# A change to a kernel

A Trainium2 kernel in raw Bass. Each change is traced through the code before it is run; then its result is given, and at the end why.

## The inputs

From the reference program:

~~~python
kernel_name = 'mk_gnn_preln_d4_gnn_r32_599a65'
~~~

The reference program's inputs, by name, type and shape:

~~~text
x: float32 [3125, 128]
src: int32 [50000]
dst: int32 [50000]
edge_attr_16: float32 [50000, 16]
edge_attr_20: float32 [50000, 20]
edge_attr_32: float32 [50000, 32]
edge_weight1: float32 [50000, 1]
L0_gnn_W_node: float32 [128, 128]
L0_gnn_fc1: float32 [32, 128]
L0_gnn_b1: float32 [128]
L0_gnn_fc2: float32 [128, 128]
L0_gnn_b2: float32 [128]
L0_gnn_fc3: float32 [128, 128]
L0_gnn_b3: float32 [128]
L0_gnn_W_sh: float32 [16, 128]
L0_gnn_aW1: float32 [160, 128]
L0_gnn_ab1: float32 [128]
L0_gnn_aW2: float32 [128, 128]
L0_gnn_ab2: float32 [128]
L0_gnn_aW3: float32 [128, 8]
L0_gnn_ab3: float32 [8]
L0_gnn_W_out: float32 [128, 128]
L1_gnn_W_ee: float32 [277, 128]
L1_gnn_b_ee: float32 [128]
L1_gnn_W_res: float32 [128, 128]
L1_gnn_b_res: float32 [128]
L1_gnn_Wq: float32 [3, 128, 384]
L1_gnn_bq: float32 [3, 384]
L1_gnn_Wk: float32 [3, 128, 384]
L1_gnn_bk: float32 [3, 384]
L1_gnn_Wv: float32 [3, 128, 384]
L1_gnn_bv: float32 [3, 384]
L1_gnn_We: float32 [3, 128, 384]
L1_gnn_be: float32 [3, 384]
L1_gnn_Ws: float32 [3, 128, 128]
L1_gnn_bs: float32 [3, 128]
L1_gnn_W_ctr: float32 [256, 128]
L1_gnn_b_ctr: float32 [128]
L2_gnn_W_self0: float32 [128, 128]
L2_gnn_W_neigh0: float32 [128, 128]
L2_gnn_b0: float32 [128]
L2_gnn_W_self1: float32 [128, 128]
L2_gnn_W_neigh1: float32 [128, 128]
L2_gnn_b1: float32 [128]
L3_gnn_W1: float32 [128, 256]
L3_gnn_b1: float32 [256]
L3_gnn_g1: float32 [256]
L3_gnn_be1: float32 [256]
L3_gnn_W2: float32 [256, 256]
L3_gnn_b2: float32 [256]
L3_gnn_g2: float32 [256]
L3_gnn_be2: float32 [256]
L3_gnn_W3: float32 [256, 128]
L3_gnn_b3: float32 [128]
L3_gnn_g3: float32 [128]
L3_gnn_be3: float32 [128]
~~~

## The kernel

This version passes the check below. Parts that the changes do not touch are left out, as marked.

~~~python
from contextlib import ExitStack, contextmanager
import concourse.bass as bass
from concourse import mybir
F32 = mybir.dt.float32
BF16 = mybir.dt.bfloat16
I32 = mybir.dt.int32
I16 = mybir.dt.int16
ALU = mybir.AluOpType
ACT = mybir.ActivationFunctionType
AX = mybir.AxisListType
RMAX = bass.bass_isa.ReduceOp.max
RADD = bass.bass_isa.ReduceOp.add
N, E, D, H = 3125, 50000, 128, 3
EA, SH, GEO, AH = 32, 16, 20, 8
WN = 42
NW = -(-N // WN)
NP = NW * WN
WH = WN * H
T = 6
S = 128 * T
V, HN, TH = 2, WN // 2, T // 2
HS, HW = S // V, HN * H
NV = NW * V
NH = V
BM, NB = 3 * WN, NW // 3
CE = 512
NCU, NWU = 4, 3
NC = NCU * -(-E // (NCU * CE))
EP = NC * CE
EW = max(EP, E + S) + 256
# ... lines 31 to 33 left out
GQ = max(q for q in range(1, 7) if EW % q == 0)
NCOL, NCH = 450, 7
WC, NWC = 5, 15
CW = WC * WN
GK = GEO + 1
SW = 2 * D + GK
QUERY_PARTS = (0, 0, 1, 0, 2, 1)
GEO_PARTS = (0, 1, 0, 2, 0, 1)
PAIRS = len(GEO_PARTS)
KS = PAIRS * GK
# ... lines 44 to 50 left out
class Steps:
    def __init__(self, sem, names, ahead=0):
        self.sem, self.per, self.ahead = sem, len(names), ahead
        self.at = {n: k + 1 for k, n in enumerate(names)}
    def of(self, turn, name):
        return (turn + self.ahead) * self.per + self.at[name]
    def prime(self, eng):
        eng.sem_inc(self.sem, self.ahead * self.per)
class Kit:
    def __init__(self, nc, dram, ctx):
        self.nc, self.dram, self.ctx = nc, dram, ctx
        self.old = []
        self.rows_in = [ctx.enter_context(nc.semaphore(f"rows_in{u}")) for u in range(5)]
        self.general_rows = [ctx.enter_context(nc.semaphore(f"general_rows{u}")) for u in range(8)]
        self.geo_out = ctx.enter_context(nc.semaphore("geo_out"))
        self.rows_base = [0] * 5
        self.ps = ctx.enter_context(nc.psum_tensor("ps", [128, 8, 512], F32))
    def keep(self, name, shape, dt=F32):
        return self.ctx.enter_context(self.nc.sbuf_tensor(name, shape, dt))
    @contextmanager
    def phase(self, name):
        nc = self.nc
        sems = ExitStack()
        used = []
        def sem(what):
            used.append(sems.enter_context(nc.semaphore(f"{name}_{what}")))
            return used[-1]
        with ExitStack() as bufs:
            def sb(what, shape, dt=F32):
                return bufs.enter_context(nc.sbuf_tensor(f"{name}_{what}", shape, dt))
# ... lines 81 to 89 left out
def bc(ap, shape):
    return ap.to_broadcast(shape)
def prepare(k):
    nc, d = k.nc, k.dram
    k.ident = k.keep("ident", [128, 128])
    k.far = k.keep("far", [128, 128], BF16)
    k.mean = k.keep("mean", [128, 128])
    k.centre = k.keep("centre", [128, 128])
    k.ones = k.keep("ones", [128, 128])
    k.iota_wn = k.keep("iota_wn", [128, WN])
    k.eps = k.keep("eps", [128, 1])
    k.xT = k.keep("xT", [128, NP])
# ... lines 102 to 104 left out
    k.nodes = k.keep("nodes", [BM, NC])
# ... lines 106 to 110 left out
    with k.phase("prep") as (sb, sem, block, hop):
# ... lines 112 to 118 left out
        first = sb("first", [128, 128])
# ... lines 120 to 122 left out
        piece = sb("piece", [128, 2])
# ... lines 124 to 126 left out
        rest = sb("rest", [128, 2])
        at = sb("at", [128, 2])
# ... lines 129 to 136 left out
        edge = sb("edge", [1, 2, NC], I32)
        edgef = sb("edgef", [1, 2, NC])
        low = sb("low", [1, NC])
        high = sb("high", [1, NC])
# ... lines 141 to 146 left out
        x_in, dst_in, made, spread, pe_sums, dve = (
            sem(n) for n in ("x_in", "dst_in", "made", "spread", "pe_sums", "dve"))
# ... lines 149 to 280 left out
def layer_norm(k, name, src, out, parts=1, relu=False, gain=None, shift=None, add=False):
# ... lines 282 to 284 left out
        sq = sb("sq", [128, 3, parts, NCOL])
        std = sb("std", [128, 2, NCOL])
        rec = sb("rec", [128, 2, NCOL])
        y = sb("y", [128, 2, parts, NCOL])
        z = sb("z", [128, 2, parts, NCOL])
        centred, squared, var_ok, std_ok, rec_ok, scaled, moved, stored, made = (
            sem(n) for n in ("centred", "squared", "var_ok", "std_ok", "rec_ok", "scaled", "moved", "stored", "made"))
# ... lines 292 to 295 left out
        def cols(c):
            return slice(c * NCOL, (c + 1) * NCOL)
# ... lines 298 to 300 left out
        def _(sp):
            k.clear_old(sp)
        @block.gpsimd
        def _(pool):
            if parts > 1:
                pool.memset(mean[:, :], 1.0 / (D * parts)).then_inc(made, 1)
                pool.memset(other[:, :], -1.0 / (D * parts)).then_inc(made, 1)
                pool.wait_ge(made, 2)
                pool.affine_select(out=own[:, :], in_=other[:, :], compare_op=ALU.not_equal, fill=1.0 - 1.0 / (D * parts),
                                   base=0, pattern=[[-1, 128]], channel_multiplier=1).then_inc(made, 1)
        @block.tensor
        def _(pe):
            def centre(c):
                if c >= XB:
                    pe.wait_ge(scaled, c - XB + 1)
                for p in range(parts):
                    for q in range(parts):
                        m = nc.tensor.matmul(k.ps[:, bank(c) + p, 0:NCOL], (own if p == q else other)[:, :], src[:, q, cols(c)],
                                             start=q == 0, stop=q == parts - 1)
                m.then_inc(centred, 1)
# ... lines 321 to 346 left out
            def deviation(c):
                act.wait_ge(var_ok, c + 1)
                if c >= 2:
                    act.wait_ge(rec_ok, c - 1)
                nc.scalar.activation(std[:, c % 2, :], k.ps[:, 6 + c % 2, 0:NCOL], ACT.Sqrt,
                                     bias=k.eps[:, 0:1]).then_inc(std_ok, 1)
# ... lines 353 to 412 left out
def node_rows(k, name, srcT, weights, width, stores, parts=None):
    nc = k.nc
    with k.phase(name) as (sb, sem, block, hop):
        rows = sb("rows", [BM, 4, width])
# ... lines 417 to 424 left out
            three, rest = sb("three", [BM, 4, 3, D], BF16), sb("rest", [BM, 2, D])
            split = Steps(sem("split"), ["HI", "REST", "MID", "LO"])
# ... lines 427 to 439 left out
                    sp.wait_ge(split.sem, split.of(b, "LO"))
# ... lines 441 to 447 left out
        def _(pool):
            if w is not None:
                pool.memset(w[:, :], 0.0).then_inc(w_zero, 1)
# ... lines 451 to 464 left out
        def _(act):
            for b in range(NB):
                act.wait_ge(made, b + 1)
                if b >= 4:
                    act.wait_ge(out[b % 4], 16 * ns * (b // 4))
                    if parts is not None:
                        act.wait_ge(split.sem, split.of(b - 4, "LO"))
                nc.scalar.activation(rows[:, b % 4, :], k.ps[0:BM, b % 4, 0:width], ACT.Copy).then_inc(copied, 1)
# ... lines 473 to 500 left out
        bias = sb("bias", [128, 4])
# ... lines 502 to 513 left out
        w_in, made = sem("w_in"), sem("made")
# ... lines 515 to 537 left out
        keyed = Steps(sem("keyed"), ["SRC", "DL", "NEAR", "OK1", "BLK", "OK", "RES", "KEY0", "KEY"], 1)
# ... lines 539 to 541 left out
        loads = [(fc1[:, :], d["fc1"]), (aw1e[EA:EW_, :], d["aW1"][D:D + EA, :]), (fc2[:, :], d["fc2"]), (fc3[:, :], d["fc3"]),
                 (aw2[:, :], d["aW2"]), (wsh[EW_:SHW, :], d["W_sh"]), (aw3[:, :], d["aW3"]), (bias[:, :], d["em_bias"]),
                 (b3[:, :], d["b3"].partition_broadcast(128)), (ab3[:, :], d["ab3"].partition_broadcast(128))]
        edges = d["sd"][0:EP, :].rearrange("(c p j) s -> c p (j s)", p=128, j=4)
# ... lines 546 to 696 left out
            def middle(c, u):
                b = u % 2
                pe.wait_ge(act_.sem, act_.of(c, "H1"))
                nc.tensor.matmul(k.ps[:, HB2, :], fc2[:, :], h1[:, b, :], start=True, stop=True).then_inc(early.sem, 1)
                pe.wait_ge(act_.sem, act_.of(c, "A1"))
                nc.tensor.matmul(k.ps[:, AB, :], aw2[:, :], a1[:, b, :], start=True, stop=True).then_inc(early.sem, 1)
# ... lines 703 to 782 left out
            def nodes(i):
                nc.vector.tensor_copy(node[:, :], k.nodes[:, bass.ds(U * i, U)]).then_inc(nodes_ok.sem, 1)
# ... lines 785 to 878 left out
        part, most, total, inv = (sb(n, [128, AH]) for n in ("part", "most", "total", "inv"))
# ... lines 880 to 888 left out
        def _(sp):
            k.clear_old(sp)
            sp.dma_start(dst[:, :].rearrange("p (c j) -> p c j", j=4),
                         d["dst"][0:EP].rearrange("(c p j) -> p c j", p=128, j=4)).then_inc(dst_in, 16)
            sp.wait_ge(dst_ok, 1)
            sp.wait_ge(dve, 7)
            sp.dma_start(d["pair"][0:EP, :].rearrange("(c p j) s -> p c (j s)", p=128, j=4),
                         pair[:, :, :].rearrange("p (c j) s -> p c (j s)", j=4)).then_inc(out, 16)
            sp.wait_ge(out, 16)
        @block.gpsimd
        def _(pool):
            pool.affine_select(out=last, in_=last, compare_op=ALU.is_ge, fill=-1e30,
                               base=(E - (NC - NCU) * CE) // 4 - 1, pattern=[[-CE // 4, NCU], [0, 4 * AH]], channel_multiplier=-1).then_inc(masked, 1)
            pool.wait_ge(dve, 1)
            pool.partition_all_reduce(most[:, :], part[:, :], 128, RMAX).then_inc(pooled, 1)
            pool.wait_ge(dve, 3)
            pool.partition_all_reduce(total[:, :], part2[:, :], 128, RADD).then_inc(pooled, 1)
        @block.scalar
        def _(act):
            act.wait_ge(dve, 2)
            nc.scalar.activation(flat, flat, ACT.Exp).then_inc(exped, 1)
            act.wait_ge(dst_in, 16)
            nc.scalar.activation(pair[:, :, 1], dst[:, :], ACT.Copy).then_inc(dst_ok, 1)
# ... lines 912 to 938 left out
        rows = sb("rows", [R, U, D])
# ... lines 940 to 962 left out
        def _(pool):
            pool.memset(base[:, :], 0.0).then_inc(made, 1)
            pool.memset(one[:, :], 1.0).then_inc(made, 1)
# ... lines 966 to 986 left out
                    dve.wait_ge(turned.sem, turned.of(w, "TURN"))
# ... lines 988 to 1044 left out
                act.wait_ge(turned.sem, turned.of(w - U, "TURN"))
# ... lines 1046 to 1059 left out
def dense(k, name, outT, terms, bias=None, relu=False, add=None, parts=1):
    nc = k.nc
    with k.phase(name) as (sb, sem, block, hop):
        loads = []
# ... lines 1064 to 1075 left out
        w_in, summed, moved, stored = (sem(n) for n in ("w_in", "summed", "moved", "stored"))
        tmp = sb("tmp", [128, 2, NCOL])
        @block.sync
        def _(sp):
            k.clear_old(sp)
            for to, src in loads:
                sp.dma_start(to, src).then_inc(w_in, 16)
        @block.tensor
        def _(pe):
            pe.wait_ge(w_in, 16 * len(loads))
            for n in range(NCH * parts):
                c, p = divmod(n, parts)
                if n >= 4:
                    pe.wait_ge(stored, n - 3)
                for q, (w, feat) in enumerate(prog[p]):
                    m = nc.tensor.matmul(k.ps[:, n % 4, 0:NCOL], w[:, :], feat[:, c * NCOL:(c + 1) * NCOL],
                                         start=q == 0, stop=q == len(prog[p]) - 1)
                m.then_inc(summed, 1)
        @block.vector
        def _(dve):
            dve.wait_ge(w_in, 16 * len(loads))
            for n in range(NCH * parts):
                c, p = divmod(n, parts)
                cols = slice(c * NCOL, (c + 1) * NCOL)
                dve.wait_ge(summed, n + 1)
                src = k.ps[:, n % 4, 0:NCOL]
                if bt is None:
                    if add is None:
                        nc.vector.tensor_copy(outT[:, p, cols], src).then_inc(stored, 1)
                    else:
                        nc.vector.tensor_tensor(outT[:, p, cols], add[:, cols], src, ALU.add).then_inc(stored, 1)
                elif add is not None:
                    nc.vector.scalar_tensor_tensor(outT[:, p, cols], src, bt[:, p:p + 1], add[:, cols], ALU.add,
                                                   ALU.add).then_inc(stored, 1)
                elif relu:
                    nc.vector.tensor_scalar(outT[:, p, cols], src, bt[:, p:p + 1], 0.0, ALU.add, ALU.max).then_inc(stored, 1)
# ... lines 1112 to 1168 stand in the diff
        wq = sb("wq", [D, H * D])
        wkT = sb("wkT", [D, H, D])
        we = sb("we", [D, H * D])
        w_eeT = sb("w_eeT", [D, 2 * D + GK + 1])
        hb = sb("hb", [D, 4, H])
        eg = sb("eg", [D, H, D + GK])
        q = sb("q", [D, U, H, CW])
        qt = sb("qt", [D, U, WC * V, 2, H, HN])
        rest = sb("rest", [GK, U, WC * V, H, HN])
        part = sb("part", [GK, U, 3, WC * V, H, HN], BF16)
        w_in, mixed, mixed_c = sem("w_in"), sem("mixed"), sem("mixed_c")
# ... lines 1180 to 1183 left out
        dve_ = Steps(sem("dve"), ["REST0", "REST1", "MID", "LO"], U)
        heads = (slice(0, 2), slice(2, 3))
        loads = [(wq[:, :], d["Wq"][l]), (wkT[:, :, :], d["WkT"][l].rearrange("(h c) i -> c h i", c=D)), (we[:, :], d["We"][l]),
# ... lines 1187 to 1192 left out
        def _(sp):
            k.clear_old(sp)
            for to, src in loads:
                sp.dma_start(to, src).then_inc(w_in, 16)
            for u in range(U):
                sp.sem_inc(out[u], outs)
            with sp.Fori(0, NWC // U) as i:
                for u in range(U):
                    c = U * i + u
                    sp.wait_ge(act_.sem, act_.of(c, f"QK{H - 1}"))
                    sp.dma_start(d[f"qt{l % 2}"][bass.ds(c * WC, WC), :, :, :].rearrange("w k t n -> k w (t n)"),
                                 qt[:, u, :, :, :, :].rearrange("k (w v) t h n -> k w (v t h n)", v=V)).then_inc(out[u], 16)
                    sp.wait_ge(dve_.sem, dve_.of(c, "LO"))
                    for n, t in enumerate(QUERY_PARTS):
                        sp.dma_start(d[f"qs{l % 2}"][bass.ds(c * WC, WC), n * GK:(n + 1) * GK, :].rearrange("w k n -> k w n"),
# ... lines 1208 to 1215 stand in the diff
            for h in range(H):
                nc.tensor.matmul(k.ps[:, h, 0:D + GK], we[:, h * D:(h + 1) * D], w_eeT[:, D:2 * D + GK],
                                 start=True, stop=True).then_inc(mixed, 1)
            pe.wait_ge(mixed_c, H)
            def first(c):
                cols = bass.ds(c * CW, CW)
                pe.wait_ge(act_q.sem, act_q.of(c - 1, f"Q{H - 1}"))
                for h in range(H):
                    m = nc.tensor.matmul(k.ps[:, h // 2, (h % 2) * CW:(h % 2 + 1) * CW], wq[:, h * D:(h + 1) * D],
                                         x[:, cols], start=True, stop=True)
                m.then_inc(pe_q, 1)
            def second(c, u):
                for h in range(H):
                    pe.wait_ge(act_q.sem, act_q.of(c, f"Q{h}"))
                    pe.wait_ge(act_.sem, act_.of(c - 1, f"QK{h}"))
                    nc.tensor.matmul(k.ps[:, 4 + h, 0:CW], wkT[:, h, :], q[:, u, h, :], start=True, stop=True)
# ... lines 1232 to 1249 left out
        def _(act):
# ... lines 1251 to 1253 left out
            def queries(c, u):
                act.wait_ge(pe_q, c + 1)
                for h in range(H):
                    nc.scalar.activation(q[:, u, h, :], k.ps[:, h // 2, (h % 2) * CW:(h % 2 + 1) * CW], ACT.Identity,
                                         bias=hb[:, 0, h:h + 1]).then_inc(act_q.sem, 1)
            def keys(c, u, i):
# ... lines 1260 to 1299 left out
def attention_windows(k, l, h0, x, outT):
# ... lines 1301 to 1304 left out
    M = 64 + HW
# ... lines 1306 to 1310 left out
    with k.phase(f"aw{l}") as (sb, sem, block, hop):
        src = sb("src", [128, U, T], I32)
        geoS = sb("geoS", [KS, U, S], BF16)
        qt = sb("qt", [D, U, V, 2, HW])
# ... lines 1315 to 1322 left out
        mx, neg, den, den3, inv = (sb(n, [M, U]) for n in ("mx", "neg", "den", "den3", "inv"))
        wv, we, ex = (sb(n, [D, H * D]) for n in ("wv", "we", "ex"))
        w_eeT = sb("w_eeT", [D, 2 * D + GK + 1])
        ws, wr, skip, eh = (sb(n, [D, D]) for n in ("ws", "wr", "skip", "eh"))
        eg = sb("eg", [GK, H * D])
        hb, bs = sb("hb", [D, 4, H]), sb("bs", [D, 4])
        bias, vb, vsum, vall = sb("bias", [D, 1]), sb("vb", [D, 1]), sb("vsum", [D, H]), sb("vall", [D, 1])
# ... lines 1330 to 1332 left out
        cleared, w_in, mixed, mixed_c = sem("cleared"), sem("w_in"), sem("mixed"), sem("mixed_c")
        if queries:
            wq, we2 = sb("wq", [D, H * D]), sb("we2", [D, H * D])
            wqT, kb, abc = sb("wqT", [D, H * D]), sb("kb", [D, H, D + D + GK]), sb("abc", [D, H, D + D + GK])
            hb2, ab = sb("hb2", [D, 4, H]), sb("ab", [D, H, 3])
            qt2 = sb("qt2", [D, WC * V, 2, H, HN])
            geo, rest = sb("geo", [GK, WC * V, H, HN]), sb("rest", [GK, WC * V, H, HN])
            part = sb("part", [GK, 3, WC * V, H, HN], BF16)
            rows = sb("rows", [CW // 2, 2, D])
            xs = sb("xs", [D, CW])
            w2_in, query_mixed, query_mixed_c = sem("w2_in"), sem("query_mixed"), sem("query_mixed_c")
            rows_out, qt_out, qs_out = sem("rows_out"), sem("qt_out"), sem("qs_out")
# ... lines 1345 to 1362 left out
        summed = Steps(sem("summed"), ["AG"], U)
# ... lines 1364 to 1374 left out
        FEATURES, SCORE, TURN, SUM = (0, 1, 0), (2, 3, 2, 3, 2), 4, 5
        TS, OUT, ROWS, QK, GEO_BANK = (7, 6, 7, 6, 7), 6, 7, (6, 6, 7), (7, 6)
# ... lines 1377 to 1414 left out
                sp.wait_ge(geo_ok.sem, geo_ok.of(c, "LO"))
# ... lines 1416 to 1524 left out
                    pe.wait_ge(out_ok.sem, out_ok.of(c - 1, "SUM"))
# ... lines 1526 to 1581 left out
                pe.wait_ge(out_ok.sem, out_ok.of(c, "X"))
# ... lines 1583 to 1679 left out
                act.wait_ge(soft.sem, soft.of(w, "NEG"))
# ... lines 1681 to 1702 left out
            def copy_keys(c, h):
                if h == 0:
                    act.wait_ge(qt_out, c * 16 + 16)
                act.wait_ge(queried.sem, queried.of(c, f"QK{h}"))
                for n in range(2):
                    nc.scalar.activation(qt2[:, :, n, h, :], k.ps[:, QK[h], n * CW:(n + 1) * CW].rearrange("p (w n) -> p w n", n=HN),
                                         ACT.Identity, bias=ab[:, h, n:n + 1]).then_inc(query_ok.sem, 1)
            def copy_geometry(c, n):
                if n == 0:
                    act.wait_ge(geo_ok.sem, geo_ok.of(c - 1, "REST"))
                act.wait_ge(queried.sem, queried.of(c, f"GEO{n}"))
                for q, h in enumerate((0, 1) if n == 0 else (2,)):
                    nc.scalar.activation(geo[:, :, h, :], k.ps[0:GK, GEO_BANK[n], q * CW:(q + 1) * CW].rearrange("p (w n) -> p w n", n=HN),
                                         ACT.Identity, bias=ab[0:GK, h, 2:3]).then_inc(query_ok.sem, 1)
# ... lines 1717 to 1915 left out
                    dve.wait_ge(geo_ok.sem, geo_ok.of(c, "LO"))
# ... lines 1917 to 1919 left out
                dve.wait_ge(out_ok.sem, out_ok.of(c, "X"))
        for u in range(U):
            k.rows_base[u] += NW // U * 16 * T
def general_outputs(k, l, h0, x, outT):
    nc, d = k.nc, k.dram
    U = 3
    with k.phase(f"go{l}") as (sb, sem, block, hop):
        wv = sb("wv", [D, H * D])
        we = sb("we", [D, H * D])
        w_eeT = sb("w_eeT", [D, 2 * D + GK + 1])
        ws = sb("ws", [D, D])
        wr = sb("wr", [D, D])
        hb = sb("hb", [D, 4, H])
        bs = sb("bs", [D, 4])
        bias = sb("bias", [D, 1])
# ... lines 1935 to 1943 left out
        w_in, mixed, mixed_c, deg_in = sem("w_in"), sem("mixed"), sem("mixed_c"), sem("deg_in")
# ... lines 1945 to 1949 left out
        loads = [(wv[:, :], d["Wv"][l]), (we[:, :], d["We"][l]), (w_eeT[:, :], d["W_eeT"]), (ws[:, :], d["Ws"][l]),
                 (wr[:, :], d["W_res"]), (hb[:, :, :], d["hb"][l]), (bs[:, :], d["bs"])]
# ... lines 1952 to 1991 left out
                pe.wait_ge(dve_.sem, dve_.of(c - (1 if u == 0 else 2), "Y"))
# ... lines 1993 to 2030 left out
        def _(dve):
# ... lines 2032 to 2052 left out
            with dve.Fori(0, NWC // U) as i:
                for u in range(U):
# ... lines 2055 to 2063 left out
                    dve.wait_ge(s, dve_.of(c, "Y"))
# ... lines 2065 to 2070 left out
            dve.wait_ge(s, dve_.of(NWC - 1, "RELU" if l else "OUT"))
@contextmanager
def only(k, fits):
    nc = k.nc
    before, k.old = k.old, []
    with nc.If(nc.values_load(k.fits[0:1, 0:1], min_val=0, max_val=1) == fits):
        yield
    used, sems = k.old
    both = ExitStack()
# ... lines 2080 to 2097 stand in the diff
            with only(k, 0):
                general_attention(k, l)
                general_outputs(k, l, h0[:, 0, :], now[:, 0, :], x[:, 0, :])
                if l < 2:
                    node_rows(k, f"lr{l + 1}", x[:, 0, :], None, D, [(d[f"lrows{l + 1}"][:, 0:D], 0, D)])
                    attention_queries(k, l + 1, x[:, 0, :])
                else:
                    dense(k, "ctr", k.xT[:, :].unsqueeze(1), [[(d["W_ctr"][0:D, :], h0[:, 0, :]), (d["W_ctr"][D:2 * D, :], x[:, 0, :])]],
                          bias=d["b_ctr"], add=k.xT[:, :])
            now = x
def degree_scales(k, inv_deg, dinv):
    nc, d = k.nc, k.dram
    with k.phase("deg") as (sb, sem, block, hop):
        deg, most, inv, root, inv_root = (sb(n, [BM, NB]) for n in ("deg", "most", "inv", "root", "inv_root"))
        deg_in, most_ok, root_ok, done, out, spread = (sem(n) for n in ("deg_in", "most_ok", "root_ok", "done", "out", "spread"))
        def view(ap):
            return ap.rearrange("(p j) -> p j", j=NB)
        @block.gpsimd
        def _(pool):
            pool.sem_inc(hop["pool"], 1)
        @block.tensor
        def _(pe):
            pe.sem_inc(hop["pe"], 1)
        @block.sync
        def _(sp):
            k.clear_old(sp)
            sp.dma_start(deg[:, :], view(d["deg"])).then_inc(deg_in, 16)
# ... lines 2125 to 2132 left out
        def _(act):
            act.wait_ge(deg_in, 16)
            nc.scalar.activation(root[:, :], deg[:, :], ACT.Sqrt, bias=k.ones[0:BM, 0:1]).then_inc(root_ok, 1)
        @block.vector
        def _(dve):
            dve.wait_ge(deg_in, 16)
            nc.vector.tensor_scalar(most[:, :], deg[:, :], 1.0, None, ALU.max).then_inc(most_ok, 1)
            dve.wait_ge(most_ok, 1)
            nc.vector.reciprocal(inv[:, :], most[:, :]).then_inc(done, 1)
            dve.wait_ge(root_ok, 1)
            nc.vector.reciprocal(inv_root[:, :], root[:, :]).then_inc(done, 1)
class Turns:
    def __init__(self, sem, names):
        self.sem, self.at, total = sem, {}, 0
# ... lines 2147 to 2150 left out
    def of(self, i, name):
        return self.at[i, name]
def node_layers(k, out):
    nc, d = k.nc, k.dram
    SIZES = (4, 4, 4, 4, 3, 3, 3)
    FIRST = tuple(sum(SIZES[:c]) for c in range(len(SIZES)))
    LAYERS = ("n0", "n1", "c1", "c2", "c3")
    PARTS = dict(n0=1, n1=1, c1=1, c2=2, c3=1)
    WIDTH = dict(x=D, n0=D, n1=D, c1=2 * D, c2=2 * D, c3=D)
# ... lines 2160 to 2177 left out
    ROWS = ("b20", "b21", "cb1", "cg1", "cbe1", "cb2", "cg2", "cbe2", "cb3", "cg3", "cbe3")
# ... lines 2179 to 2181 left out
        xN = sb("xN", [BM, NB, D])
        t, xc, rest = (sb(n, [BM, 4, 2 * D]) for n in ("t", "xc", "rest"))
# ... lines 2184 to 2186 left out
        total, neg, squares, std, rec, both = (sb(n, [BM, 4]) for n in ("total", "neg", "squares", "std", "rec", "both"))
# ... lines 2188 to 2194 left out
        hT = k.xT
        adj_in = [sem(f"adj_in{u}") for u in range(2)]
        out_done = [sem(f"out_done{u}") for u in range(2)]
        deg_in, rows_in, w_in = (sem(n) for n in ("deg_in", "rows_in", "w_in"))
        summed, made, mixed, made_id = (sem(n) for n in ("summed", "made", "mixed", "made_id"))
# ... lines 2200 to 2217 left out
        def nodes(c):
            return slice(FIRST[c] * BM, (FIRST[c] + SIZES[c]) * BM)
# ... lines 2220 to 2250 left out
        def _(pool):
            nc.gpsimd.tensor_copy(idb[:, :], k.ident[:, :]).then_inc(made_id, 1)
# ... lines 2253 to 2295 left out
                    pe.wait_ge(dve_.sem, dve_.of(i, dict(x="Y", c2="SHIFT", c3="RES")[kind]))
# ... lines 2297 to 2303 left out
            def mix(i):
                kind, c = turns[i]
                pe.wait_ge(moved.sem, moved.of(i, "MOVE"))
                for j in range(SIZES[c]):
                    for p in range(2):
                        m = nc.tensor.matmul(k.ps[0:BM, 4, j * D:(j + 1) * D], flat[:, p, j * BM:(j + 1) * BM], w3[:, p, :],
                                             start=p == 0, stop=p == 1)
                m.then_inc(mixed, 1)
# ... lines 2312 to 2445 left out
                def across(v):
                    return bc(v.unsqueeze(2), shape)
# ... lines 2448 to 2562 left out
                def _(sp):
                    k.clear_old(sp)
                    for n, to in cols.items():
                        sp.dma_start(to, d["c" + n]).then_inc(w_in, 16)
                    sp.wait_ge(w_in, 16 * len(cols))
# ... lines 2568 to 2582 left out
        def _(sp):
            k.clear_old(sp)
            sp.dma_start(out, k.xT[:, :]).then_inc(done, 16)
            sp.wait_ge(done, 16)
# ... lines 2587 to 2677 left out
        def _(act):
            if rows is None:
                with act.If(act.value_load(k.fits[0:1, 0:1], min_val=0, max_val=1) == 0):
                    for b in range(NB):
                        act.wait_ge(turned, b + 1)
                        if b:
                            act.wait_ge(node_out, 16 * b)
                        nc.scalar.activation(node[:, :], k.ps[0:BM, 3, 0:parts * D], ACT.Copy).then_inc(copied, 1)
# ... lines 2686 to 2737 left out
def general_attention(k, l):
# ... lines 2739 to 2744 left out
    with k.phase(f"ga{l}") as (sb, sem, block, hop):
# ... lines 2746 to 2879 left out
        def _(dve):
# ... lines 2881 to 2884 left out
            for n in ps_:
# ... lines 2886 to 2926 left out
                elif n == 1:
                    nc.vector.tensor_scalar(total[:, :], total[:, :], 1e-16, float(H), ALU.add, ALU.mult).then_inc(between, 1)
                    dve.wait_ge(between, 2)
                    nc.vector.reciprocal(total[:, :], total[:, :]).then_inc(between, 1)
                    dve.wait_ge(between, 3)
def gnn_kernel(nc, dram, out):
    with ExitStack() as ctx:
        dram = dict(dram, tab0=nc.dram_tensor("s_tab0", (NP, 3, D), BF16).ap(), dst16=nc.dram_tensor("s_dst16", (EP,), I16).ap(),
                    qt0=dram["qt"], qs0=dram["qs"], qt1=nc.dram_tensor("s_qt1", (NW, D, 2, WH), F32).ap(),
                    qs1=nc.dram_tensor("s_qs1", (NW, KS, WH), BF16).ap())
        k = Kit(nc, dram, ctx)
        prepare(k)
        with ExitStack() as l0:
            hT = l0.enter_context(nc.sbuf_tensor("l0_hT", [128, 1, NP], F32))
            x3 = k.xT[:, :].unsqueeze(1)
            layer_norm(k, "ln0", x3, hT, relu=True)
            d = dram
            node_rows(k, "rows0", hT[:, 0, :], [(0, D, d["W_node"]), (D, D // 2, d["aW1"][0:D // 2, :]),
                                                (2 * D, D // 2, d["aW1"][D // 2:D, :])], 3 * D,
                      [(d["rows0"], 0, 2 * D), (d["rows0d"], 2 * D, D)], parts=(2 * D, d["tab0"]))
            with ExitStack() as l0a:
                a_all = l0a.enter_context(nc.sbuf_tensor("a_all", [128, NC, 4, AH], F32))
                edge_messages(k, a_all)
                edge_softmax(k, a_all)
# ... lines 2951 to 2959 stand in the diff
            node_layers(k, out)
        with k.phase("end") as (sb, sem, block, hop):
            @block.sync
            def _(sp):
                k.clear_old(sp)
def kernel(**inputs):
    import numpy as np
# ... lines 2967 to 2970 left out
    src = np.zeros(EW, np.int32)
    dst = np.full(EW, NP - 1, np.int32)
    src[:E], dst[:E] = a["src"], a["dst"]
# ... lines 2974 to 2977 left out
    geo = np.zeros((EW, GK), f32)
    geo[:E, 0:1], geo[:E, 1:1 + GEO] = a["edge_weight1"], a["edge_attr_20"]
    xT = np.zeros((D, NP), f32)
# ... lines 2981 to 3006 left out
    for n, v in host.items():
        arrays["in_" + n] = np.ascontiguousarray(v)
        dram[n] = nc.dram_tensor("in_" + n, v.shape, mybir.dt.from_np(v.dtype), kind="ExternalInput").ap()
    for n, shape, dt in (("rows0", (NP, 2 * D), F32), ("rows0d", (NP, D), F32), ("msg", (EW, D), F32), ("pair", (EW, 2), F32),
# ... lines 3011 to 3013 left out
        dram[n] = nc.dram_tensor("s_" + n, shape, dt).ap()
# ... lines 3015 to 3018 left out
~~~

## The check

Each version is built for the chip and then run in the instruction-level simulator with its race detector on. The run must end, and the outputs must be finite and agree with the reference within bounds. A version can fail by a data race, a semaphore race, a deadlock, NaN or inf, wrong values, a read of memory that it has not written, or a refusal by the build. The simulator fills memory that was never written with NaN and refuses most reads of bytes that still belong to an earlier tile.

## Change 1, to the kernel above

~~~diff
--- before.py
+++ after.py
@@ -1112,57 +1112,305 @@
                 else:
                     nc.vector.tensor_scalar(outT[:, p, cols], src, bt[:, p:p + 1], None, ALU.add).then_inc(stored, 1)
             dve.wait_ge(stored, NCH * parts)
-def geometry_parts(k, part):
+def node_features(k, hT, aggT):
     nc, d = k.nc, k.dram
-    rows, size, pieces = GK * GQ, EW // GQ, 4
-    step = size // pieces
-    with k.phase("gp") as (sb, sem, block, hop):
-        geo = sb("geo", [rows, size])
-        rest = sb("rest", [rows, size])
-        geo_in = [sem(f"geo_in{n}") for n in range(pieces)]
-        hi_ok, rest_ok, mid_ok, lo_ok = (sem(n) for n in ("hi_ok", "rest_ok", "mid_ok", "lo_ok"))
-        done = (hi_ok, mid_ok, lo_ok)
+    SIZES = (4, 4, 4, 4, 3, 3, 3)
+    FIRST = tuple(sum(SIZES[:c]) for c in range(len(SIZES)))
+    NG_ = len(SIZES)
+    READY = tuple(BM * (FIRST[i] + SIZES[i]) // CW for i in range(NG_))
+    chunks = [range(READY[i - 1] if i else 0, READY[i]) for i in range(NG_)]
+    of_chunk = [next(i for i in range(NG_) if c in chunks[i]) for c in range(NWC)]
+    pieces = 4
+    grows, step = GK * GQ, EW // GQ // pieces
+    with k.phase("mid") as (sb, sem, block, hop):
+        w_out = sb("w_out", [D, D])
+        wq, we, wqT = sb("wq", [D, H * D]), sb("we", [D, H * D]), sb("wqT", [D, H * D])
+        w_eeT = sb("w_eeT", [D, 2 * D + GK + 1])
+        kb, abc = sb("kb", [D, H, 2 * D + GK]), sb("abc", [D, H, 2 * D + GK])
+        hb, ab = sb("hb", [D, 4, H]), sb("ab", [D, H, 3])
+        xc, sq = sb("xc", [BM, 4, D]), sb("sq", [BM, 4, D])
+        xN, h = sb("xN", [BM, 2, 4, D]), sb("h", [BM, 2, 4, D])
+        total, neg, squares, std, rec = (sb(n, [BM, 4]) for n in ("total", "neg", "squares", "std", "rec"))
+        qt = sb("qt", [D, 2, WC * V, 2, H, HN])
+        geo, rest = (sb(n, [GK, 2, WC * V, H, HN]) for n in ("geo", "rest"))
+        part = sb("part", [GK, 2, 3, WC * V, H, HN], BF16)
+        edges = sb("edges", [grows, pieces, step])
+        epart = sb("epart", [grows, 2, 3, step], BF16)
+        w_in, out_in, mixed, mixed_c = sem("w_in"), sem("out_in"), sem("mixed"), sem("mixed_c")
+        summed, x_in, h_turned, x_turned = (sem(n) for n in ("summed", "x_in", "h_turned", "x_turned"))
+        h_moved, x_moved, squared, rooted = (sem(n) for n in ("h_moved", "x_moved", "squared", "rooted"))
+        keyed, key_ok, placed, place_ok = (sem(n) for n in ("keyed", "key_ok", "placed", "place_ok"))
+        hi_ok, mid_ok = sem("hi_ok"), sem("mid_ok")
+        edges_in = [sem(f"edges_in{n}") for n in range(pieces)]
+        rows_out, qt_out, qs_out = ([sem(f"{n}{u}") for u in range(2)] for n in ("rows_out", "qt_out", "qs_out"))
+        edge_ = Steps(sem("edge"), ["HI", "REST", "MID", "LO"])
+        norm = Steps(sem("norm"), ["SUM", "NEG", "CEN", "SQS", "REC", "Y", "RES", "SUM2", "NEG2", "CEN2", "SQS2", "REC2", "H"])
+        split = Steps(sem("split"), ["REST", "LO"])
+        loads = [(wq[:, :], d["Wq"][0]), (we[:, :], d["We"][0]), (w_eeT[:, :], d["W_eeT"]),
+                 (kb[:, :, 0:D], d["WkT"][0].rearrange("(h c) i -> c h i", c=D)), (hb[:, :, :], d["hb"][0])]
+        TURN, X_IN, GEO_BANK = 4, 2, (5, 3)
+        def nodes(i):
+            return slice(FIRST[i] * BM, (FIRST[i] + SIZES[i]) * BM)
+        def cols(c):
+            return slice(c * CW, (c + 1) * CW)
+        def three(n, bank):
+            return k.ps[0:BM, bank, :].rearrange("m (j f) -> m j f", f=D)[:, 0:n, :]
         def view(ap):
             return ap.rearrange("f (q c) -> (f q) c", q=GQ)
-        def piece(n):
-            return slice(n * step, (n + 1) * step)
         @block.sync
         def _(sp):
             k.clear_old(sp)
+            sp.dma_start(w_out[:, :], d["W_out"]).then_inc(out_in, 16)
+            for to, src in loads:
+                sp.dma_start(to, src).then_inc(w_in, 16)
             for n in range(pieces):
-                sp.dma_start(geo[:, piece(n)], view(d["geoT"])[:, piece(n)]).then_inc(geo_in[n], 16)
-            for n in range(pieces):
+                sp.dma_start(edges[:, n, :], view(d["geoT"])[:, n * step:(n + 1) * step]).then_inc(edges_in[n], 16)
+            def store_edges(n):
                 for i, t in enumerate(GEO_PARTS):
-                    sp.wait_ge(done[t], n + 1)
-                    sp.dma_start(view(d["geoS"][i * GK:(i + 1) * GK, :])[:, piece(n)], part[t][:, piece(n)]).then_inc(k.geo_out, 16)
-        k.geo_parts_out = 16 * pieces * PAIRS
+                    sp.wait_ge(edge_.sem, edge_.of(n, ("HI", "MID", "LO")[t]))
+                    sp.dma_start(view(d["geoS"][i * GK:(i + 1) * GK, :])[:, n * step:(n + 1) * step], epart[:, n % 2, t, :]
+                                 ).then_inc(k.geo_out, 16)
+            for i in range(NG_):
+                u = i % 2
+                sp.wait_ge(norm.sem, norm.of(i, "H"))
+                for to in (d["lrows0"], d["lrows1"][:, D:2 * D], d["lrows2"][:, D:2 * D]):
+                    sp.dma_start(to[nodes(i), :].rearrange("(j m) f -> m j f", m=BM), h[:, u, 0:SIZES[i], :]).then_inc(rows_out[u], 16)
+                if i < pieces:
+                    store_edges(i)
+                for c in chunks[i]:
+                    sp.wait_ge(key_ok, 2 * H * (c + 1))
+                    sp.dma_start(d["qt0"][c * WC:(c + 1) * WC, :, :, :].rearrange("w k t n -> k w (t n)"),
+                                 qt[:, c % 2, :, :, :, :].rearrange("k (w v) t h n -> k w (v t h n)", v=V)).then_inc(qt_out[c % 2], 16)
+                    sp.wait_ge(split.sem, split.of(c, "LO"))
+                    for n, t in enumerate(QUERY_PARTS):
+                        sp.dma_start(d["qs0"][c * WC:(c + 1) * WC, n * GK:(n + 1) * GK, :].rearrange("w k n -> k w n"),
+                                     part[:, c % 2, t, :, :, :].rearrange("k (w v) h n -> k w (v h n)", v=V)).then_inc(qs_out[c % 2], 16)
+            for u in range(2):
+                sp.wait_ge(rows_out[u], 16 * 3 * len(range(u, NG_, 2)))
+                sp.wait_ge(qt_out[u], 16 * len(range(u, NWC, 2)))
+                sp.wait_ge(qs_out[u], 16 * PAIRS * len(range(u, NWC, 2)))
+            sp.wait_ge(k.geo_out, 16 * pieces * PAIRS)
+        @block.gpsimd
+        def _(pool):
+            def edge_part(n, t):
+                s, u, e = edge_.sem, n % 2, edges[:, n, :]
+                if t == 0:
+                    pool.wait_ge(edges_in[n], 16)
+                    if n >= 2:
+                        pool.wait_ge(k.geo_out, 16 * PAIRS * (n - 1))
+                    nc.gpsimd.tensor_copy(epart[:, u, 0, :], e).then_inc(s, 1)
+                elif t == 1:
+                    pool.wait_ge(s, edge_.of(n, "HI"))
+                    nc.gpsimd.tensor_tensor(e, e, epart[:, u, 0, :], ALU.subtract).then_inc(s, 1)
+                elif t == 2:
+                    pool.wait_ge(s, edge_.of(n, "REST"))
+                    nc.gpsimd.tensor_copy(epart[:, u, 1, :], e).then_inc(s, 1)
+                else:
+                    pool.wait_ge(s, edge_.of(n, "MID"))
+                    nc.gpsimd.tensor_tensor(epart[:, u, 2, :], e, epart[:, u, 1, :], ALU.subtract).then_inc(s, 1)
+            def high(c):
+                pool.wait_ge(place_ok, H * (c + 1))
+                if c >= 2:
+                    pool.wait_ge(qs_out[c % 2], 16 * PAIRS * (c // 2))
+                nc.gpsimd.tensor_copy(part[:, c % 2, 0, :, :, :], geo[:, c % 2, :, :, :]).then_inc(hi_ok, 1)
+            def middle(c):
+                pool.wait_ge(split.sem, split.of(c, "REST"))
+                nc.gpsimd.tensor_copy(part[:, c % 2, 1, :, :, :], rest[:, c % 2, :, :, :]).then_inc(mid_ok, 1)
+            for t in range(4):
+                edge_part(0, t)
+            for c in range(NWC):
+                high(c)
+                if c < 4 * (pieces - 1):
+                    edge_part(1 + c // 4, c % 4)
+                middle(c)
+        @block.tensor
+        def _(pe):
+            def output(i):
+                if i >= 2:
+                    pe.wait_ge(norm.sem, norm.of(i - 2, "CEN"))
+                for j in range(SIZES[i]):
+                    b = slice((FIRST[i] + j) * BM, (FIRST[i] + j + 1) * BM)
+                    to = k.ps[0:BM, i % 2, j * D:(j + 1) * D]
+                    nc.tensor.matmul(to, aggT[:, b], w_out[:, :], start=True, stop=False)
+                    m = nc.tensor.matmul(to, hT[:, b], k.ident[:, :], start=False, stop=True)
+                m.then_inc(summed, 1)
+            def turn_x_in(i):
+                if i:
+                    pe.wait_ge(norm.sem, norm.of(i - 1, "RES"))
+                for j in range(SIZES[i]):
+                    b = slice((FIRST[i] + j) * BM, (FIRST[i] + j + 1) * BM)
+                    m = nc.tensor.transpose(k.ps[0:BM, X_IN, j * D:(j + 1) * D], k.xT[:, b], k.ident[:, :])
+                m.then_inc(x_in, 1)
+            def turn_h(i):
+                pe.wait_ge(norm.sem, norm.of(i, "H"))
+                if i:
+                    pe.wait_ge(x_moved, i)
+                for j in range(SIZES[i]):
+                    m = nc.tensor.transpose(k.ps[:, TURN, j * BM:(j + 1) * BM], h[:, i % 2, j, :], k.ident[0:BM, 0:BM])
+                m.then_inc(h_turned, 1)
+            def turn_x(i):
+                pe.wait_ge(h_moved, i + 1)
+                for j in range(SIZES[i]):
+                    m = nc.tensor.transpose(k.ps[:, TURN, j * BM:(j + 1) * BM], xN[:, i % 2, j, :], k.ident[0:BM, 0:BM])
+                m.then_inc(x_turned, 1)
+            def mix(n):
+                if n == 0:
+                    pe.wait_ge(w_in, 16 * len(loads))
+                    for q in range(H):
+                        nc.tensor.transpose(k.ps[:, 6, q * D:(q + 1) * D], wq[:, q * D:(q + 1) * D], k.ident[:, :])
+                    for q in range(H):
+                        m = nc.tensor.matmul(k.ps[:, 7, q * (D + GK):(q + 1) * (D + GK)], we[:, q * D:(q + 1) * D],
+                                             w_eeT[:, D:2 * D + GK], start=True, stop=True)
+                    m.then_inc(mixed, 1)
+                else:
+                    pe.wait_ge(mixed_c, 2)
+                    for q in range(H):
+                        nc.tensor.matmul(k.ps[:, (6, 7, 5)[q], 0:2 * D + GK], wqT[:, q * D:(q + 1) * D], kb[:, q, :], start=True, stop=True)
+                    for q in range(H):
+                        for t, (at, rows_) in enumerate(((0, D), (D, D), (2 * D, GK))):
+                            m = nc.tensor.matmul(k.ps[0:rows_, 3, 3 * q + t:3 * q + t + 1], kb[:, q, at:at + rows_], hb[:, 0, q:q + 1],
+                                                 start=True, stop=True)
+                    m.then_inc(mixed, 1)
+            def keys(c):
+                for q in range(H):
+                    fill = H * c + q
+                    if fill >= 2:
+                        pe.wait_ge(key_ok, 2 * (fill - 1))
+                    for n in range(2):
+                        m = nc.tensor.matmul(k.ps[:, 6 + fill % 2, n * CW:(n + 1) * CW], abc[:, q, n * D:(n + 1) * D], hT[:, cols(c)],
+                                             start=True, stop=True)
+                    m.then_inc(keyed, 1)
+            def geometry(c):
+                if c:
+                    pe.wait_ge(place_ok, H * c)
+                for q in range(H):
+                    n, at = divmod(q, 2)
+                    m = nc.tensor.matmul(k.ps[0:GK, GEO_BANK[n], at * CW:(at + 1) * CW], abc[:, q, 2 * D:2 * D + GK], hT[:, cols(c)],
+                                         start=True, stop=True)
+                m.then_inc(placed, 1)
+            pe.wait_ge(out_in, 16)
+            output(0)
+            turn_x_in(0)
+            output(1)
+            mix(0)
+            mix(1)
+            for i in range(NG_):
+                turn_h(i)
+                if i + 1 < NG_:
+                    turn_x_in(i + 1)
+                if i + 2 < NG_:
+                    output(i + 2)
+                if i == 0:
+                    pe.wait_ge(mixed_c, 7)
+                pe.wait_ge(h_moved, i + 1)
+                for c in chunks[i]:
+                    keys(c)
+                    geometry(c)
+                    if c == chunks[i].start:
+                        turn_x(i)
         @block.scalar
         def _(act):
-            def high(n):
-                act.wait_ge(geo_in[n], 16)
-                nc.scalar.activation(part[0][:, piece(n)], geo[:, piece(n)], ACT.Copy).then_inc(hi_ok, 1)
-            def middle(n):
-                act.wait_ge(rest_ok, n + 1)
-                nc.scalar.activation(part[1][:, piece(n)], rest[:, piece(n)], ACT.Copy).then_inc(mid_ok, 1)
-            high(0)
-            for n in range(pieces):
-                if n + 1 < pieces:
-                    high(n + 1)
-                middle(n)
+            def deviation(i, second=""):
+                act.wait_ge(norm.sem, norm.of(i, "CEN" + second))
+                nc.scalar.activation(sq[:, 0:SIZES[i], :], xc[:, 0:SIZES[i], :], ACT.Square).then_inc(squared, 1)
+                act.wait_ge(norm.sem, norm.of(i, "SQS" + second))
+                nc.scalar.activation(std[:, 0:SIZES[i]], squares[:, 0:SIZES[i]], ACT.Sqrt, bias=k.eps[0:BM, 0:1], scale=1.0 / D
+                                     ).then_inc(rooted, 1)
+            def copy_keys(c):
+                if c >= 2:
+                    act.wait_ge(qt_out[c % 2], 16 * (c // 2))
+                for q in range(H):
+                    fill = H * c + q
+                    act.wait_ge(keyed, fill + 1)
+                    for n in range(2):
+                        nc.scalar.activation(qt[:, c % 2, :, n, q, :],
+                                             k.ps[:, 6 + fill % 2, n * CW:(n + 1) * CW].rearrange("p (w n) -> p w n", n=HN),
+                                             ACT.Identity, bias=ab[:, q, n:n + 1]).then_inc(key_ok, 1)
+            def copy_geometry(c):
+                act.wait_ge(placed, c + 1)
+                if c >= 2:
+                    act.wait_ge(split.sem, split.of(c - 2, "REST"))
+                for q in range(H):
+                    n, at = divmod(q, 2)
+                    nc.scalar.activation(geo[:, c % 2, :, q, :],
+                                         k.ps[0:GK, GEO_BANK[n], at * CW:(at + 1) * CW].rearrange("p (w n) -> p w n", n=HN),
+                                         ACT.Identity, bias=ab[0:GK, q, 2:3]).then_inc(place_ok, 1)
+            deviation(0)
+            deviation(0, "2")
+            act.wait_ge(mixed_c, 7)
+            for i in range(NG_):
+                act.wait_ge(h_turned, i + 1)
+                nc.scalar.activation(hT[:, nodes(i)], k.ps[:, TURN, 0:SIZES[i] * BM], ACT.Copy).then_inc(h_moved, 1)
+                for n, c in enumerate(chunks[i]):
+                    if i + 1 < NG_ and n < 2:
+                        deviation(i + 1, "2" if n else "")
+                    copy_keys(c)
+                    copy_geometry(c)
+                    if n == 0:
+                        act.wait_ge(x_turned, i + 1)
+                        nc.scalar.activation(k.xT[:, nodes(i)], k.ps[:, TURN, 0:SIZES[i] * BM], ACT.Copy).then_inc(x_moved, 1)
+            act.wait_ge(x_moved, NG_)
         @block.vector
         def _(dve):
-            def beyond_high(n):
-                dve.wait_ge(hi_ok, n + 1)
-                nc.vector.tensor_tensor(rest[:, piece(n)], geo[:, piece(n)], part[0][:, piece(n)], ALU.subtract).then_inc(rest_ok, 1)
-            def low(n):
-                dve.wait_ge(mid_ok, n + 1)
-                nc.vector.tensor_tensor(part[2][:, piece(n)], rest[:, piece(n)], part[1][:, piece(n)], ALU.subtract).then_inc(lo_ok, 1)
-            beyond_high(0)
-            for n in range(pieces):
-                if n + 1 < pieces:
-                    beyond_high(n + 1)
-                low(n)
-def attention_queries(k, l, x, wait_parts=False):
+            s = norm.sem
+            def normalise(i):
+                nb, u = SIZES[i], i % 2
+                shape = [BM, nb, D]
+                XC = xc[:, 0:nb, :]
+                def across(v):
+                    return bc(v[:, 0:nb].unsqueeze(2), shape)
+                def centre(src, second=""):
+                    nc.vector.tensor_reduce(total[:, 0:nb], src, AX.X, ALU.add).then_inc(s, 1)
+                    dve.wait_ge(s, norm.of(i, "SUM" + second))
+                    nc.vector.tensor_scalar(neg[:, 0:nb], total[:, 0:nb], -1.0 / D, None, ALU.mult).then_inc(s, 1)
+                    dve.wait_ge(s, norm.of(i, "NEG" + second))
+                    nc.vector.tensor_tensor(XC, src, across(neg), ALU.add).then_inc(s, 1)
+                    turn = 2 * i + (1 if second else 0)
+                    dve.wait_ge(squared, turn + 1)
+                    nc.vector.tensor_reduce(squares[:, 0:nb], sq[:, 0:nb, :], AX.X, ALU.add).then_inc(s, 1)
+                    dve.wait_ge(rooted, turn + 1)
+                    nc.vector.reciprocal(rec[:, 0:nb], std[:, 0:nb]).then_inc(s, 1)
+                    dve.wait_ge(s, norm.of(i, "REC" + second))
+                dve.wait_ge(summed, i + 1)
+                centre(three(nb, i % 2))
+                nc.vector.tensor_tensor(XC, XC, across(rec), ALU.mult).then_inc(s, 1)
+                dve.wait_ge(s, norm.of(i, "Y"))
+                dve.wait_ge(x_in, i + 1)
+                if i >= 2:
+                    dve.wait_ge(x_turned, i - 1)
+                nc.vector.tensor_tensor(xN[:, u, 0:nb, :], XC, three(nb, X_IN), ALU.add).then_inc(s, 1)
+                dve.wait_ge(s, norm.of(i, "RES"))
+                centre(xN[:, u, 0:nb, :], "2")
+                if i >= 2:
+                    dve.wait_ge(h_turned, i - 1)
+                    dve.wait_ge(rows_out[u], 16 * 3 * (i // 2))
+                nc.vector.scalar_tensor_tensor(h[:, u, 0:nb, :], XC, 0.0, across(rec), ALU.max, ALU.mult).then_inc(s, 1)
+            def lower(c):
+                u = c % 2
+                dve.wait_ge(hi_ok, c + 1)
+                if c >= 2:
+                    dve.wait_ge(split.sem, split.of(c - 2, "LO"))
+                nc.vector.tensor_tensor(rest[:, u, :, :, :], geo[:, u, :, :, :], part[:, u, 0, :, :, :], ALU.subtract).then_inc(split.sem, 1)
+                dve.wait_ge(mid_ok, c + 1)
+                nc.vector.tensor_tensor(part[:, u, 2, :, :, :], rest[:, u, :, :, :], part[:, u, 1, :, :, :], ALU.subtract
+                                        ).then_inc(split.sem, 1)
+            normalise(0)
+            dve.wait_ge(mixed, 1)
+            nc.vector.tensor_copy(wqT[:, :], k.ps[:, 6, 0:H * D]).then_inc(mixed_c, 1)
+            nc.vector.tensor_copy(kb[:, :, D:2 * D + GK], k.ps[:, 7, 0:H * (D + GK)].rearrange("p (h f) -> p h f", h=H)).then_inc(mixed_c, 1)
+            dve.wait_ge(mixed, 2)
+            for q in range(H):
+                nc.vector.tensor_copy(abc[:, q, :], k.ps[:, (6, 7, 5)[q], 0:2 * D + GK]).then_inc(mixed_c, 1)
+            bias_of = k.ps[:, 3, 0:3 * H].rearrange("p (h t) -> p h t", t=3)
+            nc.vector.tensor_copy(ab[:, :, 0:2], bias_of[:, :, 0:2]).then_inc(mixed_c, 1)
+            nc.vector.tensor_copy(ab[0:GK, :, 2:3], bias_of[0:GK, :, 2:3]).then_inc(mixed_c, 1)
+            for i in range(NG_):
+                if i + 1 < NG_:
+                    normalise(i + 1)
+                for c in chunks[i]:
+                    lower(c)
+            dve.wait_ge(split.sem, split.of(NWC - 1, "LO"))
+def attention_queries(k, l, x):
     nc, d = k.nc, k.dram
     U = 3
     with k.phase(f"aq{l}") as (sb, sem, block, hop):
@@ -1208,8 +1456,6 @@
                                      part[:, u, t, :, :, :].rearrange("k (w v) h n -> k w (v h n)", v=V)).then_inc(out[u], 16)
             for u in range(U):
                 sp.wait_ge(out[u], outs * (NWC // U + 1))
-            if wait_parts:
-                sp.wait_ge(k.geo_out, k.geo_parts_out)
         @block.tensor
         def _(pe):
             pe.wait_ge(w_in, 16 * len(loads))
@@ -2080,18 +2326,10 @@
     both.enter_context(sems)
     both.enter_context(before[1])
     k.old = [before[0] + used, both]
-def attention_layers(k):
+def attention_layers(k, h0, x):
     nc, d = k.nc, k.dram
     with ExitStack() as l1:
-        h0 = l1.enter_context(nc.sbuf_tensor("l1_h0", [128, 1, NP], F32))
         k.has = l1.enter_context(nc.sbuf_tensor("l1_has", [128, NP], F32))
-        x = l1.enter_context(nc.sbuf_tensor("l1_x", [128, 1, NP], F32))
-        with ExitStack() as first:
-            part = [first.enter_context(nc.sbuf_tensor(f"l1_part{t}", [GK * GQ, EW // GQ], BF16)) for t in range(3)]
-            geometry_parts(k, part)
-            layer_norm(k, "ln1", k.xT[:, :].unsqueeze(1), h0, relu=True)
-            node_rows(k, "lr0", h0[:, 0, :], None, D, [(d["lrows0"], 0, D), (d["lrows1"][:, D:2 * D], 0, D), (d["lrows2"][:, D:2 * D], 0, D)])
-            attention_queries(k, 0, h0[:, 0, :], wait_parts=True)
         now = h0
         for l in range(3):
             attention_windows(k, l, h0[:, 0, :], now[:, 0, :], x[:, 0, :])
@@ -2951,9 +3189,8 @@
             aggT = l0.enter_context(nc.sbuf_tensor("l0_aggT", [128, NP], F32))
             window_sums(k, aggT)
             general_sums(k, "gs", aggT, rows=d["msg"], weights=d["pair"], deg=d["deg"])
-            dense(k, "out0", hT, [[(d["W_out"], aggT)]], add=hT[:, 0, :])
-            layer_norm(k, "ln0b", hT, x3, add=True)
-        attention_layers(k)
+            node_features(k, hT[:, 0, :], aggT)
+            attention_layers(k, hT, aggT[:, :].unsqueeze(1))
         with only(k, 0):
             general_layers(k, out)
         with only(k, 1):
~~~

### Trace

1. Hunks in the diff's order.
 - `geometry_parts` is replaced by `node_features` (phase "mid"). It adds new SBUF tiles, uses PSUM banks 0 to 7, adds many semaphores, and uses the persistent `k.geo_out`.
 - `attention_queries` loses `wait_parts` and its `k.geo_out` wait.
 - `attention_layers(k, h0, x)` no longer allocates `h0`, `x` and `part`, and no longer calls four phases.
 - `gnn_kernel` drops `out0` and `ln0b`, calls `node_features(k, hT[:, 0, :], aggT)`, and moves `attention_layers` inside the `l0` scope with `hT` and `aggT` as its buffers.

2. Constants.
 - WN=42, NW=75, NP=3150, BM=126, NB=25, CW=210, NWC=15.
 - EP=51200, EW=51456, GQ=6, grows=126, step=2144.
 - FIRST is 0, 4, 8, 12, 16, 19, 22. READY is 504//210=2, 1008//210=4, 1512//210=7, 2016//210=9, then 11, 13, 15.
 - So `chunks` is (0,1), (2,3), (4,5,6), (7,8), (9,10), (11,12), (13,14).

3. Space. The largest new tiles per partition are `edges` at 4·2144·4=34304 bytes and `epart` at 2·3·2144·2=25728. The whole phase comes to about 113 KB beside `hT`, `aggT` and `xT` at 12600 each. The kept tiles are partly left out, but the Trainium skill's SBUF page gives about 208 KiB usable, so the margin is wide.

4. Does the mix fit its banks? Bank 6 holds 3·128=384 columns, bank 7 holds 3·149=447, and each `abc` product is 277 wide. All are at most 512. `kb[:, :, D:]` is written by DVE before `mixed_c` 2, and PE waits for that. PE waits for `mixed_c` 7 before `keys(0)` refills bank 6. These close.

5. Is `hT` overwritten by ACT before `output` has read it? ACT writes `hT[:, nodes(i)]` after `h_turned` i+1. PE issued `output(i)` before `turn_h(i)`, and the norm chain behind H(i) begins with `summed`. Chunk c of `keys` reads only columns below READY, after `h_moved`. The x written into `k.xT` is likewise read earlier through `x_in`. These close.

6. First trips, start-up. PE runs output(0), turn_x_in(0), output(1), mix(0). DVE runs normalise(0) with ACT's two `deviation` calls, then the mixing copies, then normalise(1). `deviation(1, "2")` sits on ACT at chunk 1, after chunk 0's copies. Those copies need only `keyed`, `placed` and `x_turned` 1, so normalise(1) finishes. No cycle there.

7. Pool order. Piece 0 of the edge split runs before the loop. Then for each c come `high(c)`, `edge_part(1 + c // 4, c % 4)`, `middle(c)`. So piece 1 takes c=0..3, piece 2 takes c=4..7 and piece 3 takes c=8..11. Within a piece, t=2 (MID) falls at c%4=2 and t=3 (LO) at c%4=3.

8. SP order. For each i it stores h rows, then `store_edges(i)` if i<4, then the stores of `chunks[i]`. `store_edges(n)` waits in the order of GEO_PARTS (0,1,0,2,0,1): HI, MID, HI, LO, and so on. Can a wait there depend on a chunk store that SP has not issued yet?
 - i=0: piece 0 precedes Pool's loop and waits only for `edges_in[0]`. SP goes on to store chunks 0 and 1.
 - i=1: piece 1's MID comes after `high(2)`, which needs `qs_out[0] >= 96`, that is chunk 0, issued at i=0. LO comes after `high(3)`, which needs `qs_out[1] >= 96`, chunk 1, also issued. SP passes and stores chunks 2 and 3.
 - i=2: piece 2's MID is issued at c=6, after `high(6)`.

9. The i=2 trip in numbers. `high(6)` executes `pool.wait_ge(qs_out[c % 2], 16 * PAIRS * (c // 2))`, which is `qs_out[0] >= 16·6·3 = 288`. The increments come from even chunks at 96 each: chunk 0 and chunk 2 give 192, so the third 96 must be chunk 4. Chunk 4 is in `chunks[2]`, and SP issues its stores only after `store_edges(2)` returns. SP's second wait there is `edge_.of(2, "MID")` = 2·4+3 = 11. That increment is Pool's `tensor_copy(epart[:, 0, 1, :], e)` in `edge_part(2, 2)`, which stands behind `high(6)` on the Pool queue.

10. Can another route release either side? No other line increments `qs_out[0]`, and `edge_.sem` is incremented only by Pool. Pool holds at c=6 with `edge_.sem` at 10; SP holds at 11. ACT's `copy_keys(6)` also needs `qt_out[0] >= 48`, again chunk 4, so `place_ok` for chunk 6 never arrives either. Timing does not matter; the cycle depends only on program order.

11. A second place is `pool.wait_ge(k.geo_out, 16 * PAIRS * (n - 1))` at n=2, which asks for 96 to guard `epart[:, 0]`. By c=4, `high(4)` has needed chunk 2's stores, so SP has already issued piece 1's six DMAs as well. The Trainium skill's DMA page says that DMAs in flight on one semaphore can fill the count for one another, and that completion is not FIFO per issuing engine. The 96 could therefore be met partly by piece 1. This is a possible semaphore race, reached at c=4.

12. Remaining hunks. `aggT[:, :].unsqueeze(1)` gives `x[:, 0, :]` the needed shape, and `hT` keeps its middle axis. The removed `wait_parts` wait is matched by `sp.wait_ge(k.geo_out, 16 * pieces * PAIRS)` at the end of SP's list. Other users of `k.geo_parts_out`, if any, are left out.

13. Weighing. The SP and Pool cycle at piece 2 and chunk 4 occurs on every schedule. The shared `geo_out` count is a hazard that a detector may name, and it lies a little earlier in the run, but it depends on DMA completion order. The forecast is a hang: SP waiting for `edge` at 11, Pool waiting for `qs_out0` at 288 or for `place_ok` of chunk 6.

Verdict before the run: it deadlocks (chance of passing: 3 in 100).

### Result

The version failed with a semaphore race.

~~~text
SemaphoreRace: Pool (I-5432) waits for semaphore $113 geo_out >= 96, which can be met by SP (I-5178) (incremented it to 16), SP (I-5180) (incremented it to 32), SP (I-5182) (incremented it to 48), SP (I-5184) (incremented it to 64), SP (I-5186) (incremented it to 80), SP (I-5188) (incremented it to 96) and also by SP (I-5212) (incremented it to 112), SP (I-5214) (incremented it to 128), SP (I-5216) (incremented it to 144), SP (I-5218) (incremented it to 160), SP (I-5220) (incremented it to 176), SP (I-5222) (incremented it to 192): on hardware the wait may pass after either.
~~~

## Trying a fix

Step 11 found it: Pool's wait for 96 at n=2 counts piece 0's increments 16 to 96, while piece 1's 112 to 192 are unordered. SP must await earlier pieces before storing another. Steps 8 to 10's cycle also needs pieces 1 to 3 stored after chunks 3, 7 and 11.

~~~diff
--- before.py
+++ after.py
@@ -1167,4 +1167,6 @@
                 sp.dma_start(edges[:, n, :], view(d["geoT"])[:, n * step:(n + 1) * step]).then_inc(edges_in[n], 16)
             def store_edges(n):
+                if n:
+                    sp.wait_ge(k.geo_out, 16 * PAIRS * n)
                 for i, t in enumerate(GEO_PARTS):
                     sp.wait_ge(edge_.sem, edge_.of(n, ("HI", "MID", "LO")[t]))
@@ -1176,6 +1178,6 @@
                 for to in (d["lrows0"], d["lrows1"][:, D:2 * D], d["lrows2"][:, D:2 * D]):
                     sp.dma_start(to[nodes(i), :].rearrange("(j m) f -> m j f", m=BM), h[:, u, 0:SIZES[i], :]).then_inc(rows_out[u], 16)
-                if i < pieces:
-                    store_edges(i)
+                if i == 0:
+                    store_edges(0)
                 for c in chunks[i]:
                     sp.wait_ge(key_ok, 2 * H * (c + 1))
@@ -1186,4 +1188,6 @@
                         sp.dma_start(d["qs0"][c * WC:(c + 1) * WC, n * GK:(n + 1) * GK, :].rearrange("w k n -> k w n"),
                                      part[:, c % 2, t, :, :, :].rearrange("k (w v) h n -> k w (v h n)", v=V)).then_inc(qs_out[c % 2], 16)
+                    if c % 4 == 3 and c // 4 + 1 < pieces:
+                        store_edges(c // 4 + 1)
             for u in range(2):
                 sp.wait_ge(rows_out[u], 16 * 3 * len(range(u, NG_, 2)))
~~~

Every later increment of `geo_out` now follows SP's wait for the earlier ones. Chunk 3, 7 or 11's `LO` wait already implies that its piece is split, so `store_edges` adds no cycle; Pool's waits at c=4 and c=8 need pieces 0 and 1, both issued by then. Space and totals stay the same. What remains is a fault in later phases or left-out lines, since the first run ended early. Chance of passing: 85 in 100.

The patched version passed the check.

The check reported only the race; the cycle was found by the trace. The passing run shows neither in simulation; the patched version was not run on a chip, and neither half was tested alone. The patch removes both, but two pieces' stores are no longer in flight together, since SP waits before each later piece. "SP must await" is too strong: a semaphore per buffer would do. "also needs pieces 1 to 3" is false: piece 1 could stay. The wait before piece 3 exceeds the need.

## Why change 1 failed

A later DMA in flight can fill an earlier one's count, as the Trainium skill's DMA page states. When the count is made up of DMAs' increments, an increment outside the count is safe only when it is ordered after the wait or after the counted increments.

Piece 1's increments had neither order against Pool's wait for 96. In the printed lines, the kernel before the change waited on `k.geo_out` only for its total.

The trace in hindsight. Step 13 went wrong. Step 11 had the reported fault, with its wait, count and place, but called it "a possible semaphore race". Step 13 then ranked it below the hang because "it depends on DMA completion order".

It was assumed that a hazard on a completion order is less certain than a cycle. For this check the order need only be unproved. Step 11's own argument shows that on every schedule both pieces are issued and piece 0 is unwaited when Pool arrives. That wait is at c=4; the cycle is at c=6. Setting the two trips side by side gives the answer before the run.

The hang of steps 9 and 10 holds on a recount, but it was not run, since the check stopped first. The patched version does not have it: each of pieces 1 to 3 is stored after a chunk whose `LO` wait already implies that Pool has split that piece.

To carry over. When a change waits for a partial count on a semaphore shared by several batches of DMAs, check whether a later batch can be issued before that wait with the earlier batch's completion unproved. If so, rank the race by where the wait is reached, ahead of a hang that lies further on.
